# Semaphore starting values and the matching wait thresholds across all five instruction streams of the attention and FFN program

A Trainium2 kernel in raw Bass, reviewed for correctness before it was run.

## The reference

~~~python
import numpy as np
import jax
import jax.numpy as jnp
def _softmax(x, axis=-1):
    return jax.nn.softmax(x, axis=axis)
def _gelu(x):
    return jax.nn.gelu(x, approximate=True)
def _silu(x):
    return jax.nn.silu(x)
def _sigmoid(x):
    return jax.nn.sigmoid(x)
def _layernorm(x, axis=-1, eps=1e-05):
    m = jnp.mean(x, axis=axis, keepdims=True)
    v = jnp.var(x, axis=axis, keepdims=True)
    return (x - m) / jnp.sqrt(v + eps)
def _scatter_add(tgt, idx, src, axis=0):
    return tgt.at[idx].add(src)
def _segment_sum(src, seg, n):
    return jax.ops.segment_sum(src, seg, n)
kernel_name = 'mk_recurrent_d1_jaxref_r2_b87559'
def setup_inputs(seed: int=0):
    np.random.seed(seed)
    _w = jnp.asarray
    def _L0_attn_setup():
        import jax, jax.numpy as jnp
        import numpy as np
        import math
        HIDDEN = 512
        HEADS = 16
        HEAD_DIM = HIDDEN // HEADS
        NUM_FEATURES = 64
        B, N = (4, 2048)
        def _feature_map(x, rf):
            proj = jnp.einsum('bhnd,fd->bhnf', x, rf) / jnp.sqrt(jnp.float32(NUM_FEATURES))
            norm = jnp.linalg.norm(x, axis=-1, keepdims=True)
            return jnp.exp(proj - norm)
        key = jax.random.key(seed)
        ks = jax.random.split(key, 5)
        x = jax.random.normal(ks[0], (B, N, HIDDEN), dtype=jnp.float32)
        w_qkv = jax.random.normal(ks[1], (3 * HIDDEN, HIDDEN), dtype=jnp.float32) / math.sqrt(HIDDEN)
        w_out = jax.random.normal(ks[2], (HIDDEN, HIDDEN), dtype=jnp.float32) / math.sqrt(HIDDEN)
        b_out = jnp.zeros((HIDDEN,), dtype=jnp.float32)
        random_features = jax.random.normal(ks[3], (NUM_FEATURES, HEAD_DIM), dtype=jnp.float32)
        return {'x': x, 'w_qkv': w_qkv, 'w_out': w_out, 'b_out': b_out, 'random_features': random_features}
    _L0_attn_in = _L0_attn_setup()
    def _L0_ffn_setup():
        import jax, jax.numpy as jnp
        import numpy as np
        EPS = 1e-06
        LN_EPS = 1e-05
        def _absmean_core(W):
            gamma = jnp.mean(jnp.abs(W)) + EPS
            Ws = W / gamma
            Wq = jnp.sign(Ws) * jnp.minimum(jnp.round(jnp.abs(Ws)), 1.0)
            return (Wq, gamma)
        @jax.custom_vjp
        def absmean(W):
            return _absmean_core(W)[0]
        def _absmean_fwd(W):
            Wq, gamma = _absmean_core(W)
            return (Wq, gamma)
        def _absmean_bwd(gamma, g):
            return (g / gamma,)
        absmean.defvjp(_absmean_fwd, _absmean_bwd)
        def layernorm(x, w, b, eps=LN_EPS):
            mu = jnp.mean(x, axis=-1, keepdims=True)
            var = jnp.mean((x - mu) ** 2, axis=-1, keepdims=True)
            return (x - mu) * jax.lax.rsqrt(var + eps) * w + b
        key = jax.random.key(seed)
        k1, k2, k3 = jax.random.split(key, 3)
        d, h = (512, 2048)
        B, T = (8, 1024)
        return {'x': jax.random.normal(k1, (B, T, d), jnp.float32), 'W_fc': jax.random.normal(k2, (h, d), jnp.float32), 'ln_w': jnp.ones((h,), jnp.float32), 'ln_b': jnp.zeros((h,), jnp.float32), 'W_proj': jax.random.normal(k3, (d, h), jnp.float32)}
    _L0_ffn_in = _L0_ffn_setup()
    _d = {'L0_attn_x': _L0_attn_in['x'], 'L0_attn_w_qkv': _L0_attn_in['w_qkv'], 'L0_attn_w_out': _L0_attn_in['w_out'], 'L0_attn_b_out': _L0_attn_in['b_out'], 'L0_attn_random_features': _L0_attn_in['random_features'], 'L0_ffn_W_fc': _L0_ffn_in['W_fc'], 'L0_ffn_ln_w': _L0_ffn_in['ln_w'], 'L0_ffn_ln_b': _L0_ffn_in['ln_b'], 'L0_ffn_W_proj': _L0_ffn_in['W_proj']}
    _x0 = _d['L0_attn_x']
    _d['L0_attn_x'] = jax.random.normal(jax.random.fold_in(jax.random.key(seed), 1), (4, 2048, 512), dtype=_x0.dtype)
    del _x0
    return _d
def reference(L0_attn_x, L0_attn_w_qkv, L0_attn_w_out, L0_attn_b_out, L0_attn_random_features, L0_ffn_W_fc, L0_ffn_ln_w, L0_ffn_ln_b, L0_ffn_W_proj):
    def _L0_attn_ref(x, w_qkv, w_out, b_out, random_features):
        import jax, jax.numpy as jnp
        import numpy as np
        import math
        HIDDEN = 512
        HEADS = 16
        HEAD_DIM = HIDDEN // HEADS
        NUM_FEATURES = 64
        B, N = (4, 2048)
        def _feature_map(x, rf):
            proj = jnp.einsum('bhnd,fd->bhnf', x, rf) / jnp.sqrt(jnp.float32(NUM_FEATURES))
            norm = jnp.linalg.norm(x, axis=-1, keepdims=True)
            return jnp.exp(proj - norm)
        b, n, _ = x.shape
        qkv = jnp.einsum('bnh,oh->bno', x, w_qkv)
        qkv = qkv.reshape(b, n, 3, HEADS, HEAD_DIM)
        qkv = jnp.transpose(qkv, (2, 0, 3, 1, 4))
        q, k, v = (qkv[0], qkv[1], qkv[2])
        q_prime = _feature_map(q, random_features)
        k_prime = _feature_map(k, random_features)
        kv = jnp.einsum('bhnf,bhnd->bhfd', k_prime, v)
        normalizer = jnp.einsum('bhnf,bhf->bhn', q_prime, k_prime.sum(axis=2))
        out = jnp.einsum('bhnf,bhfd->bhnd', q_prime, kv)
        out = out / (normalizer[..., None] + 1e-06)
        out = jnp.transpose(out, (0, 2, 1, 3)).reshape(b, n, HIDDEN)
        return jnp.einsum('bnh,oh->bno', out, w_out) + b_out
    def _L0_ffn_ref(x, W_fc, ln_w, ln_b, W_proj):
        import jax, jax.numpy as jnp
        import numpy as np
        EPS = 1e-06
        LN_EPS = 1e-05
        def _absmean_core(W):
            gamma = jnp.mean(jnp.abs(W)) + EPS
            Ws = W / gamma
            Wq = jnp.sign(Ws) * jnp.minimum(jnp.round(jnp.abs(Ws)), 1.0)
            return (Wq, gamma)
        @jax.custom_vjp
        def absmean(W):
            return _absmean_core(W)[0]
        def _absmean_fwd(W):
            Wq, gamma = _absmean_core(W)
            return (Wq, gamma)
        def _absmean_bwd(gamma, g):
            return (g / gamma,)
        absmean.defvjp(_absmean_fwd, _absmean_bwd)
        def layernorm(x, w, b, eps=LN_EPS):
            mu = jnp.mean(x, axis=-1, keepdims=True)
            var = jnp.mean((x - mu) ** 2, axis=-1, keepdims=True)
            return (x - mu) * jax.lax.rsqrt(var + eps) * w + b
        h = jnp.einsum('btd,hd->bth', x, absmean(W_fc))
        h = jax.nn.gelu(h, approximate=False)
        h = layernorm(h, ln_w, ln_b)
        return jnp.einsum('bth,dh->btd', h, absmean(W_proj))
    x = L0_attn_x
    xn = _layernorm(x, axis=-1)
    s = _L0_attn_ref(xn, L0_attn_w_qkv, L0_attn_w_out, L0_attn_b_out, L0_attn_random_features)
    g = _silu(_L0_ffn_ref(xn, L0_ffn_W_fc, L0_ffn_ln_w, L0_ffn_ln_b, L0_ffn_W_proj))
    x = x + s * g
    return x
_drawn_inputs = setup_inputs
def setup_inputs(seed=0):
    import zlib
    import numpy as np
    out = dict(_drawn_inputs(seed))
    spreads = {'L0_attn_b_out': (0.0, 0.1), 'L0_ffn_ln_w': (1.0, 0.2), 'L0_ffn_ln_b': (0.0, 0.1)}
    factors = {}
    for name, (base, spread) in spreads.items():
        noise = np.random.default_rng([zlib.crc32(name.encode()), seed]).standard_normal(out[name].shape)
        drawn = base * np.exp(spread * noise) if base else spread * noise
        out[name] = jnp.asarray(drawn.astype(out[name].dtype))
    for name, factor in factors.items():
        out[name] = (out[name] * factor).astype(out[name].dtype)
    return out
~~~

## The kernel before

This version passed the check below.

Parts that the change does not touch are left out, as marked.

~~~python
from contextlib import ExitStack
import numpy as np
import concourse.bass as bass
from concourse import mybir
F32 = mybir.dt.float32
F16 = mybir.dt.float16
BF16 = mybir.dt.bfloat16
I32 = mybir.dt.int32
ALU = mybir.AluOpType
ACT = mybir.ActivationFunctionType
AX = mybir.AxisListType
ABSMAX = bass.bass_isa.ReduceOp.max
P = 128
D = 512
KD = D // P
HEADS = 16
DH = D // HEADS
NF = 64
HID = 2048
NJ = HID // P
B, SEQ = 4, 2048
TOK = 512
SUB = TOK // P
TB = SEQ // TOK
PAIRS = HEADS // 2
SLOTS = 5
XS = 2 * KD * TOK
LN_EPS = 1e-5
VC = 65
GAMMA_EPS = 1e-6
DEN_EPS = 1e-6
X_UP = 2.0 ** 8
W_UP = 2.0 ** 8
QK_DOWN = 2.0 ** -11
SQ_DOWN = 2.0 ** -13
SQ_LIFT = 2.0 ** 12
G_UP = 2.0 ** 5
SQSUM_DOWN = 2.0 ** -7
# ... lines 39 to 52 left out
def build_program(nc, x, w_qkv, w_out, b_out, rf, w_fc, ln_w, ln_b, w_proj, c_ident, c_sel, c_heads, c_pick, out):
# ... lines 54 to 56 left out
    with ExitStack() as ctx:
        def sb(name, shape, dt):
            return ctx.enter_context(nc.sbuf_tensor(name, shape, dt))
        def sem(name):
            return ctx.enter_context(nc.semaphore(name))
# ... lines 62 to 66 left out
        S = sb("S", [P, TB * SUB * D], F32)
# ... lines 68 to 78 left out
        S_W, S_O, S_RF, S_E, S_NK, S_NS, S_CO, S_CR = range(8)
        col = lambda i: sc[:, i:i + 1]
        ARENA = 37376
# ... lines 82 to 86 left out
        R = 0
# ... lines 88 to 96 left out
        KVQ = 16640
# ... lines 98 to 158 left out
        RG = SUB * D
        ps = [ctx.enter_context(nc.psum_tensor(f"bank{i}", [P, 512], F32)) for i in range(8)]
# ... lines 161 to 184 left out
        v_kvb0 = sem("v_kvb0")
        v_nh, v_nl, pe_nt, v_nt = sem("v_nh"), sem("v_nl"), sem("pe_nt"), sem("v_nt")
        pe_att, a_dn, v_num = sem("pe_att"), sem("a_dn"), sem("v_num")
        v_dt, v_rt, v_rr, g_mul, g_ah, v_al = (sem("v_dt"), sem("v_rt"), sem("v_rr"), sem("g_mul"), sem("g_ah"),
                                               sem("v_al"))
        pe_fc, a_g, a_gsq = sem("pe_fc"), sem("a_g"), sem("a_gsq")
        v_gh, v_gl, v_accs, g_accg = sem("v_gh"), sem("v_gl"), sem("v_accs"), sem("g_accg")
        pe_dn, a_yb, v_aph, v_apl, pe_st = sem("pe_dn"), sem("a_yb"), sem("v_aph"), sem("v_apl"), sem("pe_st")
        v_st, v_s3, v_s4, v_s5, g_rs, v_fr = (sem("v_st"), sem("v_s3"), sem("v_s4"), sem("v_s5"), sem("g_rs"),
                                              sem("v_fr"))
        v_y1, v_y, a_th, v_u, g_us, g_o = sem("v_y1"), sem("v_y"), sem("a_th"), sem("v_u"), sem("g_us"), sem("g_o")
        xr_in, o_out = sem("xr_in"), sem("o_out")
        sp_own, a_own, g_own, v_own = sem("sp_own"), sem("a_own"), sem("g_own"), sem("v_own")
        block = ctx.enter_context(nc.Block())
        def snap(engine, value):
            return value if isinstance(value, int) else engine.snap(value)
        def settle(engine, own):
            engine.sem_inc(own, 1)
        PU, FU = 64, 66
        ROOT_STEPS = 11
        @block.sync
        def _(sp):
# ... lines 207 to 209 left out
                sp.dma_start(dst, src).then_inc(ld_small, 16)
            for h in range(4):
                sp.dma_start(rfT[h * DH:(h + 1) * DH, :], rf).then_inc(ld_small, 16)
            for c in (1, 2, 0):
                sp.dma_start(region[c].rearrange("p (k n) -> p k n", k=KD), w_qkv[:, c * D:(c + 1) * D].rearrange(
                    "(k p) n -> p k n", p=P)).then_inc(ld[c], 16)
            sp.dma_start(region[3].rearrange("p (k n) -> p k n", k=KD),
                         w_out.rearrange("(k p) n -> p k n", p=P)).then_inc(ld[3], 16)
            sp.dma_start(sel32, c_sel.rearrange("p (a b) -> p a b", a=PAIRS)).then_inc(ld_rest, 16)
            sp.dma_start(bo_h[:, :], b_out.rearrange("(a d) -> a d", a=1).partition_broadcast(P)).then_inc(ld_rest, 16)
            sp.dma_start(pick, c_pick.rearrange("q (a p) -> q a p", a=2)).then_inc(ld_rest, 16)
            def load_x(m):
                src = snap(sp, m % (B * TB))
                sp.wait_ge(ln_lo, 4 * m)
                sp.dma_start(xln, x_v[ds(src, 1)].rearrange("a p s d -> p (a s) d")).then_inc(x_in, 16)
            def ffn_io(n, load_next=None):
                for s in range(SUB):
                    sp.wait_ge(g_o, 4 * n + s + 1)
                    settle(sp, sp_own)
                    sp.wait_ge(xr_in, 64 * n + 16 * s)
                    sp.dma_start(xres[:, s % 2, :], x_v[ds(n, 1), :, s, :].rearrange(
                        "a p d -> p (a d)")).then_inc(xr_in, 16)
                    if load_next is not None and s == SUB - 1:
                        load_x(load_next)
                    if s:
                        sp.wait_ge(g_o, 4 * n + s + 2)
                        sp.dma_start(out_v[ds(n, 1), :, s - 1, :].rearrange("a p d -> p (a d)"),
                                     yb[:, s - 1, :]).then_inc(o_out, 16)
                sp.wait_ge(g_o, 4 * n + 4 + 2)
                sp.dma_start(out_v[ds(n, 1), :, SUB - 1, :].rearrange("a p d -> p (a d)"),
                             yb[:, SUB - 1, :]).then_inc(o_out, 16)
            def row(b, last):
                sp.wait_ge(pe_att, 32 * b + 32 + 2)
                settle(sp, sp_own)
                n0 = snap(sp, b * TB)
                ffn_io(n0)
                if not last:
                    load_x(snap(sp, n0 + TB + 1))
                with sp.Fori(1, TB - 1) as t:
                    ffn_io(snap(sp, b * TB + t))
                ffn_io(snap(sp, n0 + TB - 1), None if last else snap(sp, n0 + TB + 2))
                if not last:
                    with sp.Fori(2, TB) as t:
                        load_x(snap(sp, n0 + TB + t + 1))
            for t in range(TB):
                load_x(t + 1)
                if t == 0:
                    for i, c in enumerate((1, 2, 0, 3)):
                        sp.wait_ge(v_wlo, i + 1)
                        sp.dma_start(region[c], w_fc[c * P:(c + 1) * P, :]).then_inc(ld[c], 16)
                if t == 2:
                    for c in range(4):
                        sp.wait_ge(v_tern, c + 1)
                        sp.dma_start(region[c].rearrange("p (j n) -> p j n", j=4), w_proj[4 * c * P:4 * (c + 1) * P, :]
                                     .rearrange("(j p) n -> p j n", p=P)).then_inc(ld[c], 16)
            sp.wait_ge(v_abc, 2)
            with sp.Fori(0, B - 1) as b:
                row(b, False)
            row(B - 1, True)
            sp.wait_ge(o_out, 64 * B * TB)
        @block.tensor
        def _(pe):
            def mm(o, lhsT, rhs, start, stop, **kw):
                return nc.tensor.matmul(o, lhsT, rhs, start=start, stop=stop, skip_group_check=True, **kw)
            def weight_mean(q):
                pe.wait_ge(g_const, 1)
                pe.wait_ge(v_gsum, q + 1)
                mm(small[:, 80 + q:81 + q], ones32[:, :], gsum[:, q:q + 1], True, True).then_inc(pe_gsum, 1)
            def layer_norm_rows():
                pe.wait_ge(v_tern, 8)
                pe.wait_ge(v_ssb, TB)
                for j in range(NJ):
                    i = mm(small[0:6, :], lnp[:, j, :], wpj[:, j, :], j == 0, j == NJ - 1)
                i.then_inc(pe_ab, 1)
                for h in range(2):
                    pe.wait_ge(v_ab if h == 0 else v_abc, 1)
                    mm(small[:, :], pick[:, h, :], ab6, True, True).then_inc(pe_abc, 1)
                pe.wait_ge(v_abc, 2)
            def transpose_x(m, s):
# ... lines 289 to 338 left out
                pe.wait_ge(a_kp, 8 * n + 2 * s + 2)
                pe.wait_ge(p_free, u + 4 + s + 3)
                if s == 0:
                    pe.wait_ge(v_kva, 2 * n)
                for p in range(PAIRS):
                    ins = mm(kvbank[p // 4][0:VC, (p % 4) * P:(p % 4 + 1) * P], vv[:, s, p, :],
                             kp[:, s % 2, p * P:(p + 1) * P], s == 0 and p % 4 == 0, s == SUB - 1)
                ins.then_inc(pe_kv, 1)
            def out_project(u, n, s):
                pe.wait_ge(v_al, 4 * n + 4)
                pe.wait_ge(p_free, u + s + 1)
                for i, (wa, xa) in enumerate(((0, 0), (1, 0), (0, 1))):
                    for g in range(KD):
                        ins = mm(proj[s % 2][:, :], attT[:, xa, g, s * P:(s + 1) * P], wo[:, wa, g, :],
                                 i == 0 and g == 0, i == 2 and g == KD - 1)
                ins.then_inc(p_full, 1)
            def norms_T(n, b):
                pe.wait_ge(v_nl, n + 1)
                pe.wait_ge(t_ev, 16 * b + 20)
                pe.wait_ge(v_nt, n)
                for s in range(SUB):
                    ins = nc.tensor.transpose(t16[:, s, :], nrm[:, s, :], ident16[:, :])
                ins.then_inc(pe_nt, 1)
            def q_feature(f, p):
                pe.wait_ge(f_free, f + p + 1)
                o = feat[p % 2][:, :]
                c0 = (p % 2) * P
                mm(o, rfb[:, 0, c0:c0 + P], qkT[:, 0, p // 2, :], True, False)
                mm(o, rfb[:, 0, c0:c0 + P], qkT[:, 1, p // 2, :], False, False)
                mm(o, rfb[:, 1, c0:c0 + P], qkT[:, 0, p // 2, :], False, False)
            def minus_norm(p):
                mm(feat[p % 2][:, :], nsel[:, p, :], nrmT[:, :], False, True).then_inc(f_full, 1)
            def attend(n, f, p):
                pe.wait_ge(f_free, f + p + 1 + 2)
                pe.wait_ge(v_num, 8 * n + p + 1)
                pe.wait_ge(a_dn, 8 * n + p + 1)
                mm(attbank[p % 2][:, :], kvb[:, p, :], qp[:, p % 2, :], True, True).then_inc(pe_att, 1)
            def q_tile(b, t, n, u, f, off, noff, first):
                if first:
                    for j in range(2):
                        project_T(u, off, 0, (j,))
                        pe.wait_ge(v_kva, 8 * b + 8)
                        pe.wait_ge(f_free, f - 2 + j + 1)
                        for p in range(4):
                            c0 = (4 * j + p) * P
                            ins = nc.tensor.transpose(feat[j][:, p * 66:p * 66 + VC], kvs[0:VC, c0:c0 + P],
                                                      ident32[0:VC, 0:VC])
                        ins.then_inc(f_full, 1)
                    project_T(u, off, 0, (2, 3))
                    project_T(u + 4, noff, 0, (0,))
                else:
                    project_T(u, off, 0, (1, 2, 3))
                    for s in (0, 1):
                        out_project(u + 4, n - 1, s)
                square_sums(32 * b + 4 * t + 16, 8 * b + t + 4)
                if first:
                    pe.wait_ge(f_free, f + 2)
                    q_feature(f, 0)
                    q_feature(f, 1)
                    norms_T(n, b)
                    pe.wait_ge(v_nt, n + 1)
                    minus_norm(0)
                    minus_norm(1)
                else:
                    for s in (2, 3):
                        out_project(u + 4, n - 1, s)
                    norms_T(n, b)
                    q_feature(f, 0)
                    pe.wait_ge(v_nt, n + 1)
                    minus_norm(0)
                    q_feature(f, 1)
                    minus_norm(1)
                for p in range(PAIRS):
                    if p == PAIRS - 1 and not first:
                        if noff is not None:
                            project_T(u + 8, noff, 0, (0,))
                        else:
                            pe.wait_ge(f_free, f + PAIRS - 1 + 2)
                            up(snap(pe, 16 * b * TB), snap(pe, ((b * TB) % SLOTS) * XS), 0, 0)
                    attend(n, f, p)
                    if p + 2 < PAIRS:
                        q_feature(f, p + 2)
                        minus_norm(p + 2)
            def up(g0, off, j, i):
                pe.wait_ge(a_g, g0 + 1)
                for k in range(KD):
                    for a in range(2):
                        ins = mm(feat[i][:, :], wfc[:, k, ds(j * P, P)], xmov(off, a, k), k == 0 and a == 0,
                                 k == KD - 1 and a == 1)
                ins.then_inc(pe_fc, 1)
            def down_step(g0, n, j, i, first=False, last=False, p_done=None):
                pe.wait_ge(v_gl, g0 + 1 + 2)
                for s in range(SUB):
                    if first:
                        pe.wait_ge(a_yb, 4 * n - 4 + s + 1 + 4)
                    if p_done is not None and s == 2:
                        pe.wait_ge(p_free, p_done)
                    mm(down[s][:, :], gh[:, i, s * P:(s + 1) * P], wpj[:, ds(j, 1), :], first, False)
                    ins = mm(down[s][:, :], gl[:, i, s * P:(s + 1) * P], wpj[:, ds(j, 1), :], False, last)
                ins.then_inc(pe_dn, 1)
            def ffn_sums(n):
                pe.wait_ge(v_apl, 2 * n + 2)
                pe.wait_ge(v_st, 2 * n)
                for s in range(SUB):
                    for q in range(2):
                        o = small[:, 2 * s + q:2 * s + q + 1]
                        mm(o, accp[:, 2 * q, s * P:(s + 1) * P], ones16[:, 0:1], True, False)
                        ins = mm(o, accp[:, 2 * q + 1, s * P:(s + 1) * P], ones16[:, 0:1], False, True)
                ins.then_inc(pe_st, 1)
            def ffn_tile(n, off, noff, first, last, p_done=None):
                g0 = snap(pe, 16 * n)
                for i in range(2):
                    if not first:
                        up(g0 + i + 2, off, i + 2, i)
                    down_step(g0 + i, n, i, i, first=i == 0, p_done=p_done if i == 0 else None)
                    if i == 0 and not first:
                        ffn_sums(n - 1)
                with pe.Fori(1, NJ // 2 - 1) as jj:
                    j = 2 * jj
                    for i in range(2):
                        up(g0 + j + i + 2, off, j + i + 2, i)
                        down_step(g0 + j + i, n, j + i, i)
                for i in range(2):
                    if not last:
                        up(g0 + NJ + i, noff, i, i)
                    down_step(g0 + NJ - 2 + i, n, NJ - 2 + i, i, last=i == 1)
            def kv_tile(b, t, n, after_ffn=False, setup=None):
                u = snap(pe, b * PU + t * 8)
                f = snap(pe, b * FU + t * 8)
                off = snap(pe, (n % SLOTS) * XS)
                pe.wait_ge(t_ev, 4 * n + 4)
                if setup == 0:
                    pe.wait_ge(v_wlo, 1)
                if after_ffn:
                    project_T(u, off, D, (0,), banks=4 * n)
                    ffn_sums(n - 1)
                    project_T(u, off, D, (1, 2, 3), banks=4 * n)
                    pe.wait_ge(a_yb, 4 * n + 4)
                    pe.wait_ge(v_st, 2 * n)
                else:
                    project_T(u, off, D)
                if setup == 0:
                    pe.wait_ge(v_wlo, 2)
                for s in range(2):
                    project_v(u, off, s)
                square_sums(32 * b + 4 * t, 8 * b + t)
                for s in (2, 3):
                    project_v(u, off, s)
                for s in range(SUB):
                    for h in range(2):
                        k_features(f, s, h)
                    transpose_x(n + 1, s)
                    if setup in (0, 2) and s == SUB - 1:
                        weight_mean(setup // 2)
                    if s:
                        kv_sums(n, u, s - 1)
                kv_sums(n, u, SUB - 1)
            def row(b, last):
# ... lines 497 to 535 left out
        def _(act):
# ... lines 537 to 579 left out
                    split_high(u, h4, g, f - 2 if first else None)
                un = snap(act, u + (4 if first else 8))
                exp_q(n, f, 0)
                for p in range(PAIRS):
                    if p + 1 < PAIRS:
                        exp_q(n, f, p + 1)
                    if p == PAIRS - 1 and not last:
                        split_high(un, h4 + 4, 0)
                    denominators(n, p)
            def gelu_step(g0, i):
                act.wait_ge(pe_fc, g0 + 1)
                act.wait_ge(v_gl, g0 + 1)
                act.wait_ge(g_accg, g0 + 1)
                A(gbuf[:, i, :], feat[i][:, :], ACT.Gelu, scale=1.0 / X_UP).then_inc(a_g, 1)
                act.wait_ge(a_g, g0 + 3)
                act.wait_ge(v_accs, g0 + 1)
                A(gsq[:, i, :], gbuf[:, i, :], ACT.Square).then_inc(a_gsq, 1)
            def tanh_step(e):
                act.wait_ge(v_y, e + 1)
                act.wait_ge(v_u, e)
                settle(act, a_own)
                A(th, yb[:, ds(e % 4, 1), :].rearrange("p a d -> p (a d)"), ACT.Tanh, scale=0.5).then_inc(a_th, 1)
            def results(n, last):
                act.wait_ge(o_out, 64 * n)
                for s in ((2, 3, 0, 1) if last else range(SUB)):
                    act.wait_ge(pe_dn, 16 * n + 16 + 2)
                    A(yb[:, s, :], down[s][:, :], ACT.Copy).then_inc(a_yb, 1)
            def ffn_tile(n, prev, last):
                g0 = snap(act, 16 * n)
                with act.Fori(0, 2) as q:
                    for i in range(6):
                        gelu_step(g0 + 6 * q + 2 + i, i % 2)
                        if prev and i in (3, 5):
                            tanh_step(4 * n - 4 + 2 * q + i // 4)
                for i in range(2 if last else 4):
                    gelu_step(g0 + NJ - 2 + i, i % 2)
                results(n, last)
            def kv_tile(b, t, n, after_ffn=False, setup=None):
                u = snap(act, b * PU + t * 8)
                f = snap(act, b * FU + t * 8)
                if after_ffn:
                    act.wait_ge(v_gl, 16 * n + 2)
                    act.wait_ge(g_accg, 16 * n + 2)
# ... lines 623 to 673 left out
        def _(pool):
# ... lines 675 to 692 left out
                pool.wait_ge(pe_ssq, r)
                pool.wait_ge(a_sq, h4 + gg + 1)
                settle(pool, g_own)
                g.tensor_scalar(sqh[:, gg, :], sqL[:, gg % 2, :], 1.0 / SQ_LIFT, 0.0, ALU.mult,
                                ALU.add).then_inc(g_sqh, 1)
            def attention_high(n, gg):
                pool.wait_ge(v_rr, 4 * n + gg + 1)
                pool.wait_ge(v_num, 8 * n + 2 * gg + 2 + 2)
                a = at32[:, gg % 2, :]
                g.tensor_tensor(a, a, dn[:, gg % 2, :], ALU.mult).then_inc(g_mul, 1)
                pool.wait_ge(g_mul, 4 * n + gg + 1 + 2)
                settle(pool, g_own)
                g.tensor_scalar(attT[:, 0, gg, :], a, 1.0, 0.0, ALU.mult, ALU.add).then_inc(g_ah, 1)
            def q_tile(b, t, n, first, last):
                h4 = 32 * b + 16 + 4 * t
                r = 8 * b + 4 + t
                for gg in range(0 if first else 1, KD):
                    square_high(h4, r, gg)
                if first:
                    pool.wait_ge(o_out, 256 * b)
                    settle(pool, g_own)
                for gg in range(KD):
                    if gg == KD - 1 and not last:
                        square_high(h4 + 4, r + 1, 0)
                    attention_high(n, gg)
            def finish(e):
                pool.wait_ge(v_u, e + 1)
                settle(pool, g_own)
                y = yb[:, ds(e % 4, 1), :].rearrange("p a d -> p (a d)")
                g.tensor_tensor(y, y, S[:, ds((e % 16) * D, D)], ALU.mult).then_inc(g_us, 1)
                pool.wait_ge(xr_in, 16 * e + 16)
                pool.wait_ge(g_us, e + 1)
                settle(pool, g_own)
                xr = xres[:, ds(e % 2, 1), :].rearrange("p a d -> p (a d)")
                g.tensor_tensor(y, y, xr, ALU.add).then_inc(g_o, 1)
            def sum_step(g0, i):
                pool.wait_ge(a_g, g0 + 3)
                pool.wait_ge(g_accg, g0 + 2)
                g.tensor_tensor(accg, accg, gbuf[:, i, :], ALU.add).then_inc(g_accg, 1)
            def first_sum(n, g0):
                pool.wait_ge(a_g, g0 + 3)
                pool.wait_ge(v_apl, 2 * n)
                settle(pool, g_own)
                g.tensor_scalar(accg, gbuf[:, 0, :], 1.0, 0.0, ALU.mult, ALU.add).then_inc(g_accg, 1)
            def ffn_root(n):
                pool.wait_ge(v_s5, n + 1)
                g.tensor_tensor(frs[:, :], fv[:, :], mhalf[:, :], ALU.pow).then_inc(g_rs, 1)
            def ffn_tile(n, prev):
                g0 = snap(pool, 16 * n)
                first_sum(n, g0)
                sum_step(g0 + 1, 1)
                if prev:
                    ffn_root(n - 1)
                with pool.Fori(0, 2) as q:
                    for i in range(6):
                        sum_step(g0 + 6 * q + 2 + i, i % 2)
                        if prev and i in (3, 5):
                            finish(4 * n - 4 + 2 * q + i // 4)
                for i in range(2):
                    sum_step(g0 + NJ - 2 + i, i)
            pool.wait_ge(g_const, 1)
            rsqrt_x(0)
            for s in range(SUB):
                if s == SUB - 1:
                    pool.wait_ge(v_max, 6)
                    g.partition_all_reduce(gm[:, :], mx[:, :], P, ABSMAX).then_inc(g_max, 1)
                split_x(0, s)
            def kv_tile(b, t, n, after_ffn=False, setup=None):
                h4, r = 32 * b + 4 * t, 8 * b + t
                rsqrt_x(n + 1)
                if after_ffn:
                    ffn_root(n - 1)
                    pool.wait_ge(pe_st, n)
                    settle(pool, g_own)
                for gg in range(KD):
                    square_high(h4, r, gg)
                for s in range(SUB):
                    split_x(n + 1, s)
                    if after_ffn and s:
                        finish(4 * n - 4 + s - 1)
                if after_ffn:
                    finish(4 * n - 1)
            def row(b, last):
                n0 = snap(pool, b * TB)
                n3 = snap(pool, b * TB + TB - 1)
                q_tile(b, 0, n0, True, False)
                with pool.Fori(1, TB - 1) as t:
                    q_tile(b, t, snap(pool, b * TB + t), False, False)
                q_tile(b, TB - 1, n3, False, True)
                ffn_tile(n0, False)
                with pool.Fori(1, TB) as t:
                    ffn_tile(snap(pool, b * TB + t), True)
# ... lines 785 to 799 left out
        def _(dve):
# ... lines 801 to 843 left out
                    v.bn_stats(bst[:, s, :], xln[:, s, :]).then_inc(ln_st, 1)
                for s in range(SUB):
                    dve.wait_ge(ln_st, 4 * m + s + 1)
                    settle(dve, v_own)
                    v.bn_aggr(mv[:, s, :], bst[:, s, :]).then_inc(ln_mv, 1)
                dve.wait_ge(ln_mv, 4 * m + 4)
                v.tensor_scalar(ve[:, :], mv[:, :, 1], LN_EPS, None, ALU.add).then_inc(ln_ve, 1)
            def x_scales(m):
                dve.wait_ge(ln_rstd, m + 1)
                v.tensor_scalar(xsc[:, :], rstd[:, :], X_UP, None, ALU.mult).then_inc(ln_sc, 1)
                v.scalar_tensor_tensor(xnb[:, :], mv[:, :, 0], -X_UP, rstd[:, :], ALU.mult, ALU.mult).then_inc(ln_sc, 1)
            def xT_out(m, soff, s):
                dve.wait_ge(pe_t, 4 * m + s + 1 + 2)
                dst = xT[:, ds(soff, XS)].rearrange("p (a n) -> p a n", n=TOK)[:, :, s * P:(s + 1) * P]
                v.tensor_scalar(dst, t16, 1.0, None, ALU.mult).then_inc(t_ev, 1)
            for ring, size in ((p_free, 2), (f_free, 2), (v_sql, 2), (pe_kv, 4), (pe_att, 2), (v_num, 2), (a_dn, 2),
                           (g_mul, 2), (a_g, 2), (v_gl, 2), (g_accg, 2), (v_accs, 2), (a_yb, 4), (pe_t, 2),
                           (pe_dn, 2), (g_o, 2)):
                dve.sem_inc(ring, size)
            x_stats(0)
            dve.wait_ge(ld_small, 16 * 8)
            v.tensor_copy(ident16[:, :], ident32[:, :])
            then(v.tensor_copy(heads16[:, :], heads32))
            x_scales(0)
            v.tensor_reduce(mx[:, 2:3], rfT, AX.X, ALU.max, apply_absolute_value=True).then_inc(v_max, 1)
            v.tensor_reduce(mx[:, 3:4], lnwb[:, 0, :], AX.X, ALU.max, apply_absolute_value=True).then_inc(v_max, 1)
            for i, c in enumerate((1, 2, 0, 3)):
                dve.wait_ge(ld[c], 16)
                dst = mq[:, i:i + 1] if c < 3 else mx[:, 1:2]
                ins = v.tensor_reduce(dst, region[c], AX.X, ALU.max, apply_absolute_value=True)
                if i == 0:
                    ins.then_inc(v_max, 1)
                elif i < 3:
                    then(ins)
                    xT_out(0, 0, i - 1)
                else:
                    ins.then_inc(v_max, 1)
            dve.wait_ge(v_max, 4)
            v.tensor_reduce(mx[:, 0:1], mq[:, :], AX.X, ALU.max).then_inc(v_max, 2)
# ... lines 883 to 935 left out
                                           ALU.mult).then_inc(v_rt1, 1)
                after(ROOT_STEPS)
                v.tensor_tensor(rsb[:, :], ssb[:, :], rt_y[:, :], ALU.mult).then_inc(v_root, 1)
            def v_out(n, u, s):
                dve.wait_ge(p_full, u + 4 + s + 1)
                dve.wait_ge(pe_kv, 4 * n + s + 1)
                v.tensor_scalar(vv[:, s, :, 0:2 * DH], proj[s % 2][:, :].rearrange("p (h c) -> p h c", h=PAIRS),
                                QK_DOWN, None, ALU.mult).then_inc(p_free, 1)
            def k_minus_norm(n, f, s, h):
                dve.wait_ge(f_full, f + 2 * s + h + 1)
                dve.wait_ge(pe_kv, 4 * n + s + 3)
                v.tensor_tensor(kp[:, s % 2, h * D:(h + 1) * D].rearrange("p (h f) -> p h f", f=NF),
                                feat[h][:, :].rearrange("p (h f) -> p h f", f=NF),
                                bcast(nk[:, s * HEADS + 8 * h:s * HEADS + 8 * h + 8], NF),
                                ALU.subtract).then_inc(f_free, 1)
            def add_kv(n, first):
                dve.wait_ge(pe_kv, 4 * n + 4 + 4)
                dve.wait_ge(v_kva, 2 * n)
                if first:
                    dve.wait_ge(v_u, 4 * n)
                for j in range(2):
                    w = kvs[0:VC, j * D:(j + 1) * D]
                    if first:
                        v.tensor_copy(w, kvbank[j][0:VC, :]).then_inc(v_kva, 1)
                    else:
                        v.tensor_tensor(w, kvbank[j][0:VC, :], w, ALU.add).then_inc(v_kva, 1)
            def norm_rows(n, r):
                dve.wait_ge(v_root, r + 1)
                dve.wait_ge(pe_nt, n)
                rs = rsb[:, :].rearrange("p (s h) -> p s h", s=SUB)
                v.tensor_scalar(nrm[:, :, 0:HEADS], rs, 64.0, None, ALU.mult).then_inc(v_nh, 1)
                dve.wait_ge(v_nh, n + 1)
                v.scalar_tensor_tensor(nrm[:, :, HEADS:2 * HEADS], rs, 64.0, nrm[:, :, 0:HEADS], ALU.mult,
                                       ALU.subtract).then_inc(v_nl, 1)
            def norms_out(n):
                dve.wait_ge(pe_nt, n + 1)
                v.tensor_copy(nrmT[:, :], t16[:, 0:SUB, :].rearrange("p s n -> p (s n)")).then_inc(v_nt, 1)
            def clear_blocks(b):
                dve.wait_ge(g_o, 16 * b + 2)
                v.memset(kvb[:, :, :], 0.0).then_inc(v_kvb0, 1)
            def kv_blocks(b, f, j):
                dve.wait_ge(v_kvb0, b + 1)
                dve.wait_ge(f_full, f - 2 + j + 1)
                src = feat[j][:, 0:4 * 66].rearrange("p (a c) -> p a c", c=66)
                d = kvb[:, 4 * j:4 * j + 4, :]
                for h in range(2):
                    r = slice(64 * h, 64 * h + 64)
                    v.tensor_copy(d[r, :, h * DH:(h + 1) * DH], src[r, :, h * DH:(h + 1) * DH])
                    ins = v.tensor_copy(d[r, :, 64 + h * DH:64 + (h + 1) * DH], bcast(src[r, :, 64], DH))
                ins.then_inc(f_free, 1)
            def out_rows(u, toff, s):
                dve.wait_ge(p_full, u + s + 1)
                v.scalar_tensor_tensor(S[:, ds(toff + s * D, D)], proj[s % 2][:, :], col(S_CO), bo_h[:, :], ALU.mult,
                                       ALU.add).then_inc(p_free, 1)
            def numerators(n, p):
# ... lines 991 to 1038 left out
                        attention_low(n, p // 2 - 1)
                attention_low(n, 2)
            def ffn_step(g0, j, i, between=None):
                w = wn[:, ds(j, 1)]
                dve.wait_ge(a_g, g0 + 3)
                dve.wait_ge(pe_dn, g0 + 1)
                v.tensor_scalar(gh[:, i, :], gbuf[:, i, :], w, None, ALU.mult).then_inc(v_gh, 1)
                dve.wait_ge(v_gh, g0 + 1)
                v.scalar_tensor_tensor(gl[:, i, :], gbuf[:, i, :], w, gh[:, i, :], ALU.mult,
                                       ALU.subtract).then_inc(v_gl, 1)
                if between is not None:
                    between()
                    dve.wait_ge(a_gsq, g0 + 1)
                    v.tensor_scalar(accs, gsq[:, i, :], 1.0, None, ALU.mult).then_inc(v_accs, 1)
                else:
                    dve.wait_ge(a_gsq, g0 + 1)
                    dve.wait_ge(v_accs, g0 + 2)
                    v.tensor_tensor(accs, accs, gsq[:, i, :], ALU.add).then_inc(v_accs, 1)
            def split_sums(n):
                dve.wait_ge(pe_st, n)
                dve.wait_ge(g_accg, 16 * n + 16 + 2)
                v.tensor_scalar(accp[:, 0, :], accg, 1.0, None, ALU.mult).then_inc(v_aph, 1)
                dve.wait_ge(v_accs, 16 * n + 16 + 2)
                v.tensor_scalar(accp[:, 2, :], accs, SQSUM_DOWN, None, ALU.mult).then_inc(v_aph, 1)
                dve.wait_ge(v_aph, 2 * n + 1)
                v.tensor_tensor(accp[:, 1, :], accg, accp[:, 0, :], ALU.subtract).then_inc(v_apl, 1)
                dve.wait_ge(v_aph, 2 * n + 2)
                v.scalar_tensor_tensor(accp[:, 3, :], accs, SQSUM_DOWN, accp[:, 2, :], ALU.mult,
                                       ALU.subtract).then_inc(v_apl, 1)
            def ffn_stats(n):
                dve.wait_ge(pe_st, n + 1)
                q = small[:, 0:2 * SUB].rearrange("p (s q) -> p s q", q=2)
                v.tensor_scalar(nm[:, :], q[:, :, 0], -1.0 / HID, None, ALU.mult).then_inc(v_st, 1)
                v.tensor_scalar(e2[:, :], q[:, :, 1], 1.0 / (SQSUM_DOWN * HID), LN_EPS, ALU.mult,
                                ALU.add).then_inc(v_st, 1)
                dve.wait_ge(v_st, 2 * n + 2)
                v.scalar_tensor_tensor(mm[:, :], nm[:, :], -1.0, nm[:, :], ALU.mult, ALU.mult).then_inc(v_s3, 1)
                dve.wait_ge(v_s3, n + 1)
                v.tensor_tensor(mm[:, :], mm[:, :], e2[:, :], ALU.add).then_inc(v_s4, 1)
                dve.wait_ge(v_s4, n + 1)
                v.tensor_scalar(fv[:, :], mm[:, :], LN_EPS, None, ALU.max).then_inc(v_s5, 1)
            def ffn_scale(n):
                dve.wait_ge(g_rs, n + 1)
                v.tensor_scalar(fr[:, :], frs[:, :], col(S_CR), None, ALU.mult).then_inc(v_fr, 1)
            def y_rows(e, q, n=None):
                y = yb[:, ds(q, 1), :].rearrange("p a d -> p (a d)")
                dve.wait_ge(a_yb, (e + 1 if n is None else 4 * n) + 4)
                v.scalar_tensor_tensor(y, A_bc[:, :], nm[:, ds(q, 1)], y, ALU.mult, ALU.add).then_inc(v_y1, 1)
                dve.wait_ge(v_y1, e + 1)
                v.scalar_tensor_tensor(y, y, fr[:, ds(q, 1)], B_bc[:, :], ALU.mult, ALU.add).then_inc(v_y, 1)
            def silu_rows(e, q):
                y = yb[:, ds(q, 1), :].rearrange("p a d -> p (a d)")
                dve.wait_ge(a_th, e + 1)
                v.scalar_tensor_tensor(y, th, 1.0, y, ALU.add, ALU.mult).then_inc(v_u, 1)
            def ffn_tile(n, prev, stats=False, before=None):
                g0 = snap(dve, 16 * n)
                def sums_before():
                    if prev:
                        split_sums(n - 1)
                    dve.wait_ge(v_apl, 2 * n)
                if before is not None:
                    before(0)
                ffn_step(g0, 0, 0, sums_before)
                if before is not None:
                    before(1)
                ffn_step(g0 + 1, 1, 1)
                if before is not None:
                    before(2)
                    before(3)
                if prev:
                    ffn_stats(n - 1)
                    ffn_scale(n - 1)
                with dve.Fori(0, 2) as q:
                    for i in range(6):
                        ffn_step(g0 + 6 * q + 2 + i, 6 * q + 2 + i, i % 2)
                        if prev:
                            r = 2 * q + i // 4
                            if i == 2:
                                dve.wait_ge(v_fr, n)
                            if i in (2, 4):
                                y_rows(4 * n - 4 + r, r)
                            if i in (3, 5):
                                silu_rows(4 * n - 4 + r, r)
                if stats:
                    x_stats(n + 2)
                for i in range(2):
                    ffn_step(g0 + NJ - 2 + i, NJ - 2 + i, i)
            def kv_tile(b, t, n, after_ffn=False, setup=None):
                u = snap(dve, b * PU + t * 8)
                f = snap(dve, b * FU + t * 8)
                r = 8 * b + t
                h4 = 32 * b + 4 * t
                soff = snap(dve, ((n + 1) % SLOTS) * XS)
                e = 4 * n - 4
                if after_ffn:
                    split_sums(n - 1)
                    dve.wait_ge(v_apl, 2 * n)
                    dve.wait_ge(pe_dn, 16 * n + 2)
                    settle(dve, v_own)
                if isinstance(t, int) and t == 0:
                    v.memset(vv[:, :, :, 2 * DH], 1.0)
                if after_ffn:
                    x_scales(n + 1)
                else:
                    x_stats(n + 1)
                for g in range(KD):
                    if after_ffn and g > 1:
                        square_low(h4, g - 2)
                    split_low(u, h4, g)
                    if after_ffn:
                        if g == 0:
                            ffn_stats(n - 1)
                        if g == 1:
                            ffn_scale(n - 1)
                    else:
                        if g == 1:
# ... lines 1155 to 1247 left out
_INS = ["L0_attn_x", "L0_attn_w_qkv", "L0_attn_w_out", "L0_attn_b_out", "L0_attn_random_features", "L0_ffn_W_fc",
        "L0_ffn_ln_w", "L0_ffn_ln_b", "L0_ffn_W_proj"]
def kernel(**inputs):
# ... lines 1251 to 1264 left out
    for name, a in arrays.items():
        args.append(nc.dram_tensor(name, a.shape, _mybir.dt.from_np(a.dtype), kind="ExternalInput").ap())
    args.append(nc.dram_tensor("out_0", (B, SEQ, D), F32, kind="ExternalOutput").ap())
# ... lines 1268 to 1271 left out
~~~

## The change

Eight semaphores (`o_out`, `v_u`, `v_apl`, `pe_st`, `v_st`, `pe_nt`, `v_nt`, `xr_in`) were waited on with thresholds computed from tile indices, and these come to 0 on the first tile. The Vector stream now gives each of them one starting count next to the existing ring credits, and every wait on them rises by one. A first-trip wait then asks for at least 1 and is met by that starting count. Later trips keep the ordering they had.

~~~diff
--- before.py
+++ after.py
@@ -225,9 +225,9 @@
             def ffn_io(n, load_next=None):
                 for s in range(SUB):
                     sp.wait_ge(g_o, 4 * n + s + 1)
                     settle(sp, sp_own)
-                    sp.wait_ge(xr_in, 64 * n + 16 * s)
+                    sp.wait_ge(xr_in, 64 * n + 16 * s + 1)
                     sp.dma_start(xres[:, s % 2, :], x_v[ds(n, 1), :, s, :].rearrange(
                         "a p d -> p (a d)")).then_inc(xr_in, 16)
                     if load_next is not None and s == SUB - 1:
                         load_x(load_next)
@@ -265,9 +265,9 @@
             sp.wait_ge(v_abc, 2)
             with sp.Fori(0, B - 1) as b:
                 row(b, False)
             row(B - 1, True)
-            sp.wait_ge(o_out, 64 * B * TB)
+            sp.wait_ge(o_out, 64 * B * TB + 1)
         @block.tensor
         def _(pe):
             def mm(o, lhsT, rhs, start, stop, **kw):
                 return nc.tensor.matmul(o, lhsT, rhs, start=start, stop=stop, skip_group_check=True, **kw)
@@ -354,9 +354,9 @@
                 ins.then_inc(p_full, 1)
             def norms_T(n, b):
                 pe.wait_ge(v_nl, n + 1)
                 pe.wait_ge(t_ev, 16 * b + 20)
-                pe.wait_ge(v_nt, n)
+                pe.wait_ge(v_nt, n + 1)
                 for s in range(SUB):
                     ins = nc.tensor.transpose(t16[:, s, :], nrm[:, s, :], ident16[:, :])
                 ins.then_inc(pe_nt, 1)
             def q_feature(f, p):
@@ -395,17 +395,17 @@
                     pe.wait_ge(f_free, f + 2)
                     q_feature(f, 0)
                     q_feature(f, 1)
                     norms_T(n, b)
-                    pe.wait_ge(v_nt, n + 1)
+                    pe.wait_ge(v_nt, n + 1 + 1)
                     minus_norm(0)
                     minus_norm(1)
                 else:
                     for s in (2, 3):
                         out_project(u + 4, n - 1, s)
                     norms_T(n, b)
                     q_feature(f, 0)
-                    pe.wait_ge(v_nt, n + 1)
+                    pe.wait_ge(v_nt, n + 1 + 1)
                     minus_norm(0)
                     q_feature(f, 1)
                     minus_norm(1)
                 for p in range(PAIRS):
@@ -436,10 +436,10 @@
                     mm(down[s][:, :], gh[:, i, s * P:(s + 1) * P], wpj[:, ds(j, 1), :], first, False)
                     ins = mm(down[s][:, :], gl[:, i, s * P:(s + 1) * P], wpj[:, ds(j, 1), :], False, last)
                 ins.then_inc(pe_dn, 1)
             def ffn_sums(n):
-                pe.wait_ge(v_apl, 2 * n + 2)
-                pe.wait_ge(v_st, 2 * n)
+                pe.wait_ge(v_apl, 2 * n + 2 + 1)
+                pe.wait_ge(v_st, 2 * n + 1)
                 for s in range(SUB):
                     for q in range(2):
                         o = small[:, 2 * s + q:2 * s + q + 1]
                         mm(o, accp[:, 2 * q, s * P:(s + 1) * P], ones16[:, 0:1], True, False)
@@ -473,9 +473,9 @@
                     project_T(u, off, D, (0,), banks=4 * n)
                     ffn_sums(n - 1)
                     project_T(u, off, D, (1, 2, 3), banks=4 * n)
                     pe.wait_ge(a_yb, 4 * n + 4)
-                    pe.wait_ge(v_st, 2 * n)
+                    pe.wait_ge(v_st, 2 * n + 1)
                 else:
                     project_T(u, off, D)
                 if setup == 0:
                     pe.wait_ge(v_wlo, 2)
@@ -595,13 +595,13 @@
                 act.wait_ge(v_accs, g0 + 1)
                 A(gsq[:, i, :], gbuf[:, i, :], ACT.Square).then_inc(a_gsq, 1)
             def tanh_step(e):
                 act.wait_ge(v_y, e + 1)
-                act.wait_ge(v_u, e)
+                act.wait_ge(v_u, e + 1)
                 settle(act, a_own)
                 A(th, yb[:, ds(e % 4, 1), :].rearrange("p a d -> p (a d)"), ACT.Tanh, scale=0.5).then_inc(a_th, 1)
             def results(n, last):
-                act.wait_ge(o_out, 64 * n)
+                act.wait_ge(o_out, 64 * n + 1)
                 for s in ((2, 3, 0, 1) if last else range(SUB)):
                     act.wait_ge(pe_dn, 16 * n + 16 + 2)
                     A(yb[:, s, :], down[s][:, :], ACT.Copy).then_inc(a_yb, 1)
             def ffn_tile(n, prev, last):
@@ -708,20 +708,20 @@
                 r = 8 * b + 4 + t
                 for gg in range(0 if first else 1, KD):
                     square_high(h4, r, gg)
                 if first:
-                    pool.wait_ge(o_out, 256 * b)
+                    pool.wait_ge(o_out, 256 * b + 1)
                     settle(pool, g_own)
                 for gg in range(KD):
                     if gg == KD - 1 and not last:
                         square_high(h4 + 4, r + 1, 0)
                     attention_high(n, gg)
             def finish(e):
-                pool.wait_ge(v_u, e + 1)
+                pool.wait_ge(v_u, e + 1 + 1)
                 settle(pool, g_own)
                 y = yb[:, ds(e % 4, 1), :].rearrange("p a d -> p (a d)")
                 g.tensor_tensor(y, y, S[:, ds((e % 16) * D, D)], ALU.mult).then_inc(g_us, 1)
-                pool.wait_ge(xr_in, 16 * e + 16)
+                pool.wait_ge(xr_in, 16 * e + 16 + 1)
                 pool.wait_ge(g_us, e + 1)
                 settle(pool, g_own)
                 xr = xres[:, ds(e % 2, 1), :].rearrange("p a d -> p (a d)")
                 g.tensor_tensor(y, y, xr, ALU.add).then_inc(g_o, 1)
@@ -730,9 +730,9 @@
                 pool.wait_ge(g_accg, g0 + 2)
                 g.tensor_tensor(accg, accg, gbuf[:, i, :], ALU.add).then_inc(g_accg, 1)
             def first_sum(n, g0):
                 pool.wait_ge(a_g, g0 + 3)
-                pool.wait_ge(v_apl, 2 * n)
+                pool.wait_ge(v_apl, 2 * n + 1)
                 settle(pool, g_own)
                 g.tensor_scalar(accg, gbuf[:, 0, :], 1.0, 0.0, ALU.mult, ALU.add).then_inc(g_accg, 1)
             def ffn_root(n):
                 pool.wait_ge(v_s5, n + 1)
@@ -761,9 +761,9 @@
                 h4, r = 32 * b + 4 * t, 8 * b + t
                 rsqrt_x(n + 1)
                 if after_ffn:
                     ffn_root(n - 1)
-                    pool.wait_ge(pe_st, n)
+                    pool.wait_ge(pe_st, n + 1)
                     settle(pool, g_own)
                 for gg in range(KD):
                     square_high(h4, r, gg)
                 for s in range(SUB):
@@ -859,8 +859,10 @@
             for ring, size in ((p_free, 2), (f_free, 2), (v_sql, 2), (pe_kv, 4), (pe_att, 2), (v_num, 2), (a_dn, 2),
                            (g_mul, 2), (a_g, 2), (v_gl, 2), (g_accg, 2), (v_accs, 2), (a_yb, 4), (pe_t, 2),
                            (pe_dn, 2), (g_o, 2)):
                 dve.sem_inc(ring, size)
+            for event in (o_out, v_u, v_apl, pe_st, v_st, pe_nt, v_nt, xr_in):
+                dve.sem_inc(event, 1)
             x_stats(0)
             dve.wait_ge(ld_small, 16 * 8)
             v.tensor_copy(ident16[:, :], ident32[:, :])
             then(v.tensor_copy(heads16[:, :], heads32))
@@ -951,25 +953,25 @@
             def add_kv(n, first):
                 dve.wait_ge(pe_kv, 4 * n + 4 + 4)
                 dve.wait_ge(v_kva, 2 * n)
                 if first:
-                    dve.wait_ge(v_u, 4 * n)
+                    dve.wait_ge(v_u, 4 * n + 1)
                 for j in range(2):
                     w = kvs[0:VC, j * D:(j + 1) * D]
                     if first:
                         v.tensor_copy(w, kvbank[j][0:VC, :]).then_inc(v_kva, 1)
                     else:
                         v.tensor_tensor(w, kvbank[j][0:VC, :], w, ALU.add).then_inc(v_kva, 1)
             def norm_rows(n, r):
                 dve.wait_ge(v_root, r + 1)
-                dve.wait_ge(pe_nt, n)
+                dve.wait_ge(pe_nt, n + 1)
                 rs = rsb[:, :].rearrange("p (s h) -> p s h", s=SUB)
                 v.tensor_scalar(nrm[:, :, 0:HEADS], rs, 64.0, None, ALU.mult).then_inc(v_nh, 1)
                 dve.wait_ge(v_nh, n + 1)
                 v.scalar_tensor_tensor(nrm[:, :, HEADS:2 * HEADS], rs, 64.0, nrm[:, :, 0:HEADS], ALU.mult,
                                        ALU.subtract).then_inc(v_nl, 1)
             def norms_out(n):
-                dve.wait_ge(pe_nt, n + 1)
+                dve.wait_ge(pe_nt, n + 1 + 1)
                 v.tensor_copy(nrmT[:, :], t16[:, 0:SUB, :].rearrange("p s n -> p (s n)")).then_inc(v_nt, 1)
             def clear_blocks(b):
                 dve.wait_ge(g_o, 16 * b + 2)
                 v.memset(kvb[:, :, :], 0.0).then_inc(v_kvb0, 1)
@@ -1054,9 +1056,9 @@
                     dve.wait_ge(a_gsq, g0 + 1)
                     dve.wait_ge(v_accs, g0 + 2)
                     v.tensor_tensor(accs, accs, gsq[:, i, :], ALU.add).then_inc(v_accs, 1)
             def split_sums(n):
-                dve.wait_ge(pe_st, n)
+                dve.wait_ge(pe_st, n + 1)
                 dve.wait_ge(g_accg, 16 * n + 16 + 2)
                 v.tensor_scalar(accp[:, 0, :], accg, 1.0, None, ALU.mult).then_inc(v_aph, 1)
                 dve.wait_ge(v_accs, 16 * n + 16 + 2)
                 v.tensor_scalar(accp[:, 2, :], accs, SQSUM_DOWN, None, ALU.mult).then_inc(v_aph, 1)
@@ -1065,14 +1067,14 @@
                 dve.wait_ge(v_aph, 2 * n + 2)
                 v.scalar_tensor_tensor(accp[:, 3, :], accs, SQSUM_DOWN, accp[:, 2, :], ALU.mult,
                                        ALU.subtract).then_inc(v_apl, 1)
             def ffn_stats(n):
-                dve.wait_ge(pe_st, n + 1)
+                dve.wait_ge(pe_st, n + 1 + 1)
                 q = small[:, 0:2 * SUB].rearrange("p (s q) -> p s q", q=2)
                 v.tensor_scalar(nm[:, :], q[:, :, 0], -1.0 / HID, None, ALU.mult).then_inc(v_st, 1)
                 v.tensor_scalar(e2[:, :], q[:, :, 1], 1.0 / (SQSUM_DOWN * HID), LN_EPS, ALU.mult,
                                 ALU.add).then_inc(v_st, 1)
-                dve.wait_ge(v_st, 2 * n + 2)
+                dve.wait_ge(v_st, 2 * n + 2 + 1)
                 v.scalar_tensor_tensor(mm[:, :], nm[:, :], -1.0, nm[:, :], ALU.mult, ALU.mult).then_inc(v_s3, 1)
                 dve.wait_ge(v_s3, n + 1)
                 v.tensor_tensor(mm[:, :], mm[:, :], e2[:, :], ALU.add).then_inc(v_s4, 1)
                 dve.wait_ge(v_s4, n + 1)
@@ -1094,9 +1096,9 @@
                 g0 = snap(dve, 16 * n)
                 def sums_before():
                     if prev:
                         split_sums(n - 1)
-                    dve.wait_ge(v_apl, 2 * n)
+                    dve.wait_ge(v_apl, 2 * n + 1)
                 if before is not None:
                     before(0)
                 ffn_step(g0, 0, 0, sums_before)
                 if before is not None:
@@ -1131,9 +1133,9 @@
                 soff = snap(dve, ((n + 1) % SLOTS) * XS)
                 e = 4 * n - 4
                 if after_ffn:
                     split_sums(n - 1)
-                    dve.wait_ge(v_apl, 2 * n)
+                    dve.wait_ge(v_apl, 2 * n + 1)
                     dve.wait_ge(pe_dn, 16 * n + 2)
                     settle(dve, v_own)
                 if isinstance(t, int) and t == 0:
                     v.memset(vv[:, :, :, 2 * DH], 1.0)
~~~

## The check

The check is the build for the chip, then a run in the instruction-level simulator with its race detector on. The run must end, and the outputs must be finite and agree with the reference within bounds. The ways it can end:

A. it passes
B. a data race: two accesses to the same memory (SBUF, PSUM or DRAM) that nothing orders, a PSUM bank conflict among them
C. a semaphore race: a wait that different increments can meet, or an increment or clear that is not ordered with a wait and can change what the wait sees
D. deadlock or hang: instructions wait on each other for ever, whether the build finds the cycle, the simulator stops, or the run times out
E. NaN or inf turns up in an output or on the way
F. wrong values: finite, but they differ from the reference by more than the check allows
G. a read of memory that was never written or still holds another tile's data, or an access out of bounds
H. the build refuses the kernel: no space, an operand or instruction that the hardware rules do not allow, or a check of the builder such as low-precision accumulation
I. the chip stops the program with an error

## The review, before the run

The change moves no data and touches no address, shape or dtype. The risk is a wait left at its old threshold, a first wait that something else can satisfy, or an extra count that breaks a DMA semaphore.

**Completeness over the visible uses.**
- `o_out`: SP's last wait is `64 * B * TB + 1` = 1025, against 64 stores × 16 + 1 = 1025. ACT waits for `64 * n + 1` and Pool for `256 * b + 1`.
- `xr_in`: SP waits for `64 * n + 16 * s + 1` and Pool for `16 * e + 16 + 1`.
- `v_u`: the waits in `tanh_step`, `finish` and `add_kv` are all raised.
- `v_apl`: `ffn_sums`, `first_sum`, `sums_before` and DVE `kv_tile` are raised.
- `pe_st`: Pool `kv_tile`, `split_sums` and `ffn_stats` are raised.
- `v_st`: both PE waits and the one in `ffn_stats` are raised.
- `pe_nt` and `v_nt`: `norm_rows`, `norms_out`, `norms_T` and both waits before `minus_norm` are raised.

No visible wait keeps an old value. A forgotten wait in an omitted part would be one count too weak; the visible users give no sign of one.

**First-trip waits: can a wrong increment meet threshold 1?**
- `norms_T(0)` waits for `v_nt` >= 1. The next `v_nt` increment is `norms_out(0)`, which needs `pe_nt` >= 2, which follows that wait.
- `norm_rows(0)` waits for `pe_nt` >= 1. PE's first increment needs `v_nl`, which comes later in DVE order.
- `split_sums(0)` waits for `pe_st` >= 1. PE's increment needs `v_apl` >= 3, made by that same call.
- `ffn_sums(0)` waits for `v_st` >= 1. The next increment needs `pe_st` >= 2.
- `tanh_step(0)` waits for `v_u` >= 1. `silu_rows(0)` needs `a_th`.
- `results(0)` waits for `o_out` >= 1. The first store needs `finish(0)`, which needs `a_yb` from `results(0)`.
- `first_sum(0)` waits for `v_apl` >= 1. `split_sums(0)` needs the full `g_accg` count, which follows it.

Only the starting count can satisfy each of these.

**Starting count against the other producer.** `v_*` are raised by DVE itself, later in its stream. PE's first `pe_st` and `pe_nt` increments follow DVE work that comes after the loop. SP waits for `xr_in` >= 1 before its first residual load. The first `o_out` store is behind `g_o`, hence behind `v_u` from DVE. The increments are therefore ordered. Adding credit from DVE to another engine's semaphore is what the existing ring loop already does, for example on `pe_kv` and `g_o`.

**Later trips.** In `ffn_stats(n)`, `pe_st` stands at 1 + (n+1), matching `n + 1 + 1`. `v_st` then stands at 1 + 2n + 2, matching `2 * n + 2 + 1`. In `ffn_sums(n)`, `v_apl` stands at 1 + 2(n+1), matching `2 * n + 2 + 1`. Before tile n, 4n stores give 64n + 1.

**Deadlock.** The eight `dve.sem_inc(event, 1)` calls come before any DVE wait. Each threshold and its count rise by the same amount, so no cycle is added.

**Buffers.** `xres` loads are serialised by the `xr_in` wait and by `g_o`. `yb` is reused only after all stores of the previous tile. The `accp`, `small`, `nrm` and `t16` guards have the same strength as before. There are no new reads of unwritten memory and no numerical change.

**Least trust: `o_out` and `xr_in`.** These are DMA semaphores and now hold 16k + 1. The Trainium skill's "DMA: Bandwidth & Descriptors" page advises a dedicated semaphore that is 0 at first DMA use, with waits at multiples of 16. A strict checker could object. The reason behind the advice still holds here: once the single count is in, 16k + 1 is reached only when k transfers have fully landed. For `xr_in`, transfer k+1 is issued only after that value. For `o_out`, no later store can be in flight at the ACT or Pool waits.

Chances: A 82, B 3, C 7, D 3, E 0, F 1, G 1, H 2, I 1.
Forecast: A.

## The result

The version passed the check.

## Which parts matter

Each of these was run through the same check:

- the change without its part at lines 399 to 477 (from `pe.wait_ge(v_nt, n + 1)`) of the kernel before: read memory that it had not written, or went out of bounds ("RuntimeError: Attempt to read data for sbuf tensor nrmT (id: 29) accessed memory that's uninitialized")
- the change without its part at lines 599 to 719 (from `act.wait_ge(v_u, e)`) of the kernel before: failed with a data race ("RaceCondition: Single-core race (core 0) / READ(xat) without proper synchronization with prior op WRITE(xat) which is DVE instruction #586, but this READ is only synchronized with DVE instructions through #580. / Prior Instruction I-11395 : DVE TensorScalarPtr out=[dt.float32@xat_set:R[DVE_tmp_11385][[2048, 128], [1, 512]]] in=[dt.float32@xat_set:R[DVE_tmp_11385][[2048, 128], [1, 512]], dt.float32@fr_set:R[DVE_tmp_11396][[4, 128], [1, 1]], dt.float32@B_bc_set:[[512, 128], [1, 512]]] op0=AluOpType.mult reverse0=False op1=AluOpType.add reverse1=False apply")
- the change without its part at lines 955 to 1058 (from `dve.wait_ge(v_u, 4 * n)`) of the kernel before: failed with a data race ("PsumBankConflict: PSUM bank conflict (core 0): PE WRITE(bank7) and the earlier DVE READ(bank7) both use PSUM bank 7, partitions 0-31, and nothing orders them: the earlier instruction is DVE instruction #327 and engine PE is only synchronized with DVE instructions through #326. Two engines may not access one 2048-byte PSUM bank within the same 32-partition quadrant at the same time, reads included and whether or not their bytes overlap (here partitions 0-127 on DVE and 0-127 on PE): the bank is one single-ported RAM per partition and the hardware does not")

## Why

The change moves no data. It adds one starting count to eight semaphores and raises each visible wait on them by one. The count comes from the new DVE loop `for event in (o_out, v_u, v_apl, pe_st, v_st, pe_nt, v_nt, xr_in): dve.sem_inc(event, 1)`. The version holds because the two sides stay equal: a wait left at its old value can be met one count too early. The three runs with a part left out each fit that effect.

**`v_nt` and `nrmT`.** After the starting count, `v_nt` is 1, and `norms_out(0)` makes it 2. The PE stream waits for `pe.wait_ge(v_nt, n + 1 + 1)` before `minus_norm(0)`, so at n = 0 it needs 2, the value that says `nrmT` is written. With the old `n + 1` the starting count alone meets the wait. The run without that part stopped on a read of uninitialised `nrmT`, as this count predicts. That part also held the waits in `ffn_sums` and the `v_st` wait in PE `kv_tile`; whether those alone would fail was not run.

**`v_u` and `yb`.** After `silu_rows(e)` the count is 1 + (e + 1), which is what `finish` asks for with `pool.wait_ge(v_u, e + 1 + 1)`. With the old threshold, `finish(e)` may start after `silu_rows(e - 1)`, before row e has been through its own chain. The run without this part reported a race on `xat` with an earlier DVE write that uses `fr` and `B_bc`, the operands of the second instruction in `y_rows`. The message does not name the reader. `tanh_step` also waits on `v_y`, which that instruction raises, so `finish` is the natural candidate, though this is inferred. That `yb` lies in `xat` is also inferred.

**`pe_nt` and the transposed norms.** `norms_out` waits for `pe_nt` at `n + 1 + 1`. At n = 0 that is the starting count plus PE's `ins.then_inc(pe_nt, 1)`. Left at `n + 1`, DVE can read `t16` before PE's transposes, with nothing to order that read against PE's writes. The run without that part ended in a bank 7 conflict: a DVE read, #327, and a PE write ordered only through #326. This fits `norms_out` directly after `norm_rows`, but the message does not name the function, and neither that call order nor the bank of `t16` is printed. The same part held the waits in `add_kv`, `norm_rows` and `split_sums`, which were not run one by one.

**First-trip waits.** These are now at least 1 and rest on the starting count. `norms_T(0)` needs `v_nt` at 1, while the next increment, from `norms_out(0)`, needs PE's transposes, which come after that wait. `results(0)` needs `o_out` at 1, while the first store needs `finish`, which depends on `a_yb` from `results(0)`. If a semaphore were missing from the DVE loop, such a wait would have nothing to meet it. The first wait on `xr_in`, before SP's first residual load, would stand for ever. Not run.

**DMA counts.** Each transfer adds 16. Before load e, `xr_in` is 16e + 1, and after it 16e + 17, which is the threshold in `finish`. Left at `16 * e + 16`, that wait could pass with 15 of the transfer's 16 increments in. The last wait, `64 * B * TB + 1` = 1025, equals 64 stores × 16 + 1, with the same margin. Neither slip was run.

The left-out runs cover groups of waits. They show that each group is needed, but not which member of a group is essential beyond the first failure. The SP waits, Pool's `xr_in`, `first_sum` and `pe_st` waits, the `v_nt` wait in `norms_T`, and the waits in `ffn_stats` and DVE's two tile functions are supported only by counting and by the pass.

## On a chip

`o_out` and `xr_in` now hold 1 when their first DMA is issued, while the Trainium skill's "DMA: Bandwidth & Descriptors" page says a DMA semaphore must be 0 at first DMA use and waited on at multiples of 16. The simulator accepted this; whether a chip run does too is shown by nothing here.

## The review in hindsight

The forecast of A was right. The deciding step was "No visible wait keeps an old value", backed by a list going semaphore by semaphore, together with "Only the starting count can satisfy each of these". The left-out runs confirm the warning that a forgotten wait "would be one count too weak": they gave an uninitialised read, a data race and a PSUM bank conflict.

The review also named `o_out` and `xr_in` as least trustworthy and answered the doubt by counting transfers in flight, in line with the pass; the chip question stays open.

One claim went further than the listing: "The eight `dve.sem_inc(event, 1)` calls come before any DVE wait". The start of the DVE stream is not printed, so it could not be checked in full. The argument survives on the first-trip analysis and on the old ring loop sitting just above.

## What to carry to other kernels

When a semaphore is given a starting count, list every wait on it in every engine stream and raise each by the same amount. A wait left behind can pass one count early, and in the runs above, each with a group of waits left behind, this showed as an uninitialised read, a data race and a PSUM bank conflict. Check also that each first-trip wait can be met only by the starting count. A DMA semaphore should be 0 at its first DMA use on a chip; where one carries a starting count all the same, as here, compare thresholds with 16 per transfer plus the start, because one count short can let the wait pass before the last engine's data has landed.
